# A change to a kernel

A Trainium2 kernel in raw Bass. Each change is traced through the code before it is run; then its result is given, and at the end why.

## The inputs

The reference program's inputs, by name, type and shape:

~~~text
L0_attn_a_x: float32 [8, 512, 256]
L0_attn_a_Wq: float32 [256, 256]
L0_attn_a_bq: float32 [256]
L0_attn_a_Wk: float32 [256, 256]
L0_attn_a_bk: float32 [256]
L0_attn_a_Wv: float32 [256, 256]
L0_attn_a_bv: float32 [256]
L0_attn_a_Wo: float32 [256, 256]
L0_attn_a_bo: float32 [256]
L0_attn_b_scale1: float32 [256]
L0_attn_b_scale2: float32 [256]
L0_attn_b_wq: float32 [256, 256]
L0_attn_b_wk: float32 [256, 256]
L0_attn_b_wv: float32 [256, 256]
L0_attn_b_wg1: float32 [16, 256]
L0_attn_b_bg1: float32 [16]
L0_attn_b_wg2: float32 [256, 16]
L0_attn_b_bg2: float32 [256]
L0_attn_b_wog: float32 [256, 256]
L0_attn_b_bog: float32 [256]
L0_attn_b_wo: float32 [256, 256]
L0_attn_b_w_gate: float32 [1024, 256]
L0_attn_b_w_up: float32 [1024, 256]
L0_attn_b_w_down: float32 [256, 1024]
L0_ffn_router_w: float32 [16, 256]
L0_ffn_router_b: float32 [16]
L0_ffn_w1: float32 [1024, 256]
L0_ffn_b1: float32 [1024]
L0_ffn_w2: float32 [256, 1024]
L0_ffn_b2: float32 [256]
~~~

## The kernel

This version passes the check below. Parts that the changes do not touch are left out, as marked.

~~~python
from contextlib import ExitStack
import concourse.bass as bass
from concourse import mybir
ALU = mybir.AluOpType
ACT = mybir.ActivationFunctionType
AX_X = mybir.AxisListType.X
F32 = mybir.dt.float32
F32R = mybir.dt.float32r
BF16 = mybir.dt.bfloat16
P = 128
B, L, D = 8, 512, 256
H, DH = 16, 16
NC = D // P
NT = L // P
HU = P // DH
NPAIR = HU // 2
NMS = NPAIR * NT
HG = 4
OR = DH + 1
KEEP = max(1, min(L, int(0.6 * L)))
DROP = L - KEEP
# ... lines 22 to 26 left out
QS = 0.25
PASSES = ((0, 0), (0, 1), (1, 0))
VZ_STRIDE = 1160
PT_BUFS = 4
DVE_LINKS = 18
DVE_LINKS_B = 50
# ... lines 33 to 39 stand in the diff
def tasks_of(b_last, g):
    if not b_last:
        return TASKS[g]
    return [t for t in TASKS[g] if t in (("V", "O0", "mx", "O1") if g == 0 else ("O0", "O1"))]
def per_batch(kinds):
    return sum(t in kinds for g in (0, 1) for t in TASKS[g])
def constant_wait(eng, const):
    eng.wait_ge(const["ready"], const["count"])
class Link:
    def __init__(self, eng, sem, const):
        self.eng, self.sem, self.const, self.base, self.n = eng, sem, const, 0, 0
    def __call__(self, ins, alone=False):
        ins.then_inc(self.sem, 1)
        self.n += 1
        self.eng.wait_ge(self.sem, self.base + self.n)
# ... lines 55 to 57 left out
    def enter(self, i, per):
        self.start, self.per = self.n + self.base, per
        self.base, self.n = self.start + per * i, 0
    def leave(self, times):
        assert self.n == self.per, (self.n, self.per)
# ... lines 63 to 68 stand in the diff
    xT_lo = sb("xT_lo", [P, NC, L], F32R)
    xT_parts = (xT_hi, xT_lo)
    q_st = [sb(f"q_st{i}", [P, NPAIR, L], F32R) for i in range(2)]
# ... lines 72 to 77 stand in the diff
    mx = sb("mx", [P, NT, HU], F32)
    ksum = sb("ksum", [P, 2], F32)
    kmean = sb("kmean", [P, HU], F32)
    kmean_w = [sb(f"kmean_w{i}", [P, P], F32R) for i in range(2)]
    mean_sb = [sb(f"mean{i}", [HU, L], F32) for i in range(2)]
    m_hi = sb("m_hi", [HU, L], F32R)
    m_lo = sb("m_lo", [HU, L], F32R)
    sp_u = sb("sp_u", [HU, L], F32)
    spars = sb("spars", [P, L], F32)
    race = sb("race", [P, PADS + L], F32)
# ... lines 88 to 94 stand in the diff
    ve = sb("ve", [P, NT], F32)
    rstd = sb("rstd", [P, NT], F32)
    stage = [oa[:, NC * n:NC * (n + 1), :] for n in range(3)]
    w_q = [sb(f"wq_a{i}", [P, NC, D], F32R) for i in range(2)]
    w_k = [sb(f"wk_a{i}", [P, NC, D], F32R) for i in range(2)]
    w_o = [sb(f"wo_a{i}", [P, NC, D], F32R) for i in range(2)]
    w_v = sb("wv_a", [P, NC, D], F32)
# ... lines 102 to 104 left out
    bv_all = sb("bv_all", [P, D], F32)
    bo_all = sb("bo_all", [P, D], F32)
# ... lines 107 to 109 left out
    o_bank, misc = bank[6], bank[7]
    w_in, w_ready = sem("w_in"), sem("w_ready")
    stage_in = [sem(f"stage_in{n}") for n in range(3)]
    x_loaded, x_next, xn_ready = sem("x_loaded"), sem("x_next"), sem("xn_ready")
    var_ready, rstd_ready = sem("var_ready"), sem("rstd_ready")
# ... lines 115 to 120 stand in the diff
    sT_done, exp_done, pT_free = sem("sT_done"), sem("exp_done"), sem("pT_free")
    oT_ready = sem("oT_ready")
    task_done, task_free = sem("task_done"), sem("task_free")
    m_ready, m_in, sp_in = sem("m_ready"), sem("m_in"), sem("sp_in")
    sp_out = sem("sp_out")
    sel_ready, selT_done, selT_ready = sem("sel_ready"), sem("selT_done"), sem("selT_ready")
    pool_init, dve_init = sem("pool_init"), sem("dve_init")
    dve_link = sem("dve_link")
# ... lines 129 to 133 left out
    def sp(eng):
        ld = lambda out, in_, s: eng.dma_start(out, in_).then_inc(s, 16)
        ld(x_in[:, :, :], dram["x"][0].rearrange("(t p) c -> p t c", p=P), x_loaded)
        for n, name in enumerate(("Wq", "Wk", "Wo")):
            ld(stage[n], dram[name].rearrange("(c p) n -> p c n", p=P), stage_in[n])
# ... lines 139 to 152 stand in the diff
                for r, src in enumerate((m_hi, m_lo)):
                    at = 64 * e + 3 * DH + r
                    ld(q_st[buf][at:at + 1, :, :].bitcast(F32), src[e::2, :].bitcast(F32), m_in)
            ld(dram["spars"][bass.ds(w * HU, HU), :], sp_u[:, :], sp_out)
        eng.wait_ge(dve_init, 2)
        for w in range(2):
# ... lines 159 to 177 stand in the diff
        step(B - 1, 0, True)
        step(B - 1, 1, True)
        eng.wait_ge(sp_out, 16 * 2 * B)
        ld(spars[:, :], dram["spars"][:, :], sp_in)
    def pool(eng):
# ... lines 183 to 185 left out
        g.affine_select(out=head_of[:, :], in_=head_of[:, :], compare_op=ALU.is_ge, fill=0.0,
                        base=0, pattern=[[-DH, HU]], channel_multiplier=1).then_inc(pool_init, 1)
        eng.wait_ge(pool_init, 2)
        g.affine_select(out=head_of[:, :], in_=head_of[:, :], compare_op=ALU.is_ge, fill=0.0,
                        base=DH - 1, pattern=[[DH, HU]], channel_multiplier=-1).then_inc(pool_init, 1)
# ... lines 191 to 194 left out
        for buf in range(2):
            g.memset(vz[buf][:, :, :], 0.0).then_inc(pool_init, 1)
        eng.wait_ge(pool_init, 5)
        for buf in range(2):
            for gr in range(HU // HG):
                at = gr * HG * P + DH
                ones = vz[buf][:, :, at:at + HG * (P + OR)].rearrange("p t (h c) -> p t h c", c=P + OR)
                last = g.memset(ones[:, :, :, 0:1], 1.0)
        last.then_inc(pool_init, 1)
        g.memset(q_st[1][:, :, :].bitcast(F32), 0.0).then_inc(pool_init, 1)
        g.memset(k_st[1][:, :, :].bitcast(F32), 1.0).then_inc(pool_init, 1)
        with eng.Fori(0, B - 1) as b:
# ... lines 207 to 209 left out
    def dve(eng):
        v = nc.vector
        link = Link(eng, dve_link, const)
        def layer_norm(i):
            if isinstance(i, int):
# ... lines 215 to 223 left out
            v.tensor_scalar(ve[:, :], mv[:, :, 1], LN_EPS, None, ALU.add).then_inc(var_ready, 1)
# ... lines 225 to 231 left out
            c = no
            eng.wait_ge(xT_ready, i + 1)
            link(v.tensor_copy(xT_hi[:, c, :], xT[:, c, :]))
            v.tensor_tensor(xT_lo[:, c, :], xT[:, c, :], xT_hi[:, c, :].bitcast(F32),
                            ALU.subtract).then_inc(xT_split, 1)
# ... lines 237 to 244 stand in the diff
            link(v.tensor_reduce(ksum[:, 0:1], misc[:, :], AX_X, ALU.add))
            link(v.tensor_tensor(ksum[:, 1:2], ksum[:, 0:1], bkL[:, g:g + 1], ALU.add))
            link(v.tensor_scalar(kmean[:, :], head_of[:, :], ksum[:, 1:2], 1.0 / L, ALU.mult, ALU.mult))
            link(v.tensor_copy(kmean_w[0][:, 0:HU], kmean[:, :]))
            v.tensor_tensor(kmean_w[1][:, 0:HU], kmean[:, :], kmean_w[0][:, 0:HU].bitcast(F32),
                            ALU.subtract).then_inc(kmean_ready, 1)
        def values(g, no):
            eng.wait_ge(task_done, no + 1)
            for gr in range(HU // HG):
                at = gr * HG * P
                out = vz[g][:, :, at:at + HG * (P + OR)].rearrange(
                    "p t (h c) -> p t h c", c=P + OR)[:, :, :, 0:DH]
                cols = slice(gr * HG * DH, (gr + 1) * HG * DH)
                src = misc[:, :].rearrange("p (t c) -> p t c", t=NT)[:, :, cols].rearrange(
                    "p t (h d) -> p t h d", d=DH)
                bias = bv_all[:, g * P:(g + 1) * P][:, cols].rearrange("p (h d) -> p h d", d=DH)
                last = v.tensor_tensor(out, src, bias.unsqueeze(1).to_broadcast([P, NT, HG, DH]), ALU.add)
# ... lines 262 to 266 left out
        def maxima(w, no, par):
            eng.wait_ge(task_done, no + 1)
            if not (isinstance(w, int) and w == 0):
                eng.wait_ge(m_in, 64 * w)
                eng.wait_ge(sp_out, 16 * w)
            link(v.tensor_scalar(m_hi[:, :], misc[0:HU, :], -1.0, None, ALU.mult))
            v.scalar_tensor_tensor(m_lo[:, :], misc[0:HU, :], -1.0, m_hi[:, :].bitcast(F32),
                                   ALU.mult, ALU.subtract)
            eng.wait_ge(mean_ready, w + 1)
            v.tensor_tensor(sp_u[:, :], misc[0:HU, :], mean_sb[par][:, :],
                            ALU.subtract).then_inc(m_ready, 1)
        def outputs(b, g, gr, no):
            eng.wait_ge(task_done, no + 1)
            src = misc[:, 0:NT * HG * OR].rearrange("p (t h c) -> p t h c", t=NT, h=HG)
            link(v.reciprocal(rden[:, :, :], src[:, :, :, DH]))
            at = g * P + gr * HG * DH
            out = oa[:, bass.ts(b, NT), at:at + HG * DH].rearrange("p t (h d) -> p t h d", h=HG)
            v.tensor_tensor(out, src[:, :, :, 0:DH],
                            rden[:, :, :].unsqueeze(3).to_broadcast([P, NT, HG, DH]),
# ... lines 286 to 292 left out
        v.memset(k_st[0][:, :, :].bitcast(F32), 1.0).then_inc(dve_init, 1)
# ... lines 294 to 296 left out
        v.tensor_scalar(bkL[:, :], bk[:, :], float(L), None, ALU.mult)
# ... lines 298 to 301 left out
        v.memset(q_st[0][:, :, :].bitcast(F32), 0.0).then_inc(dve_init, 1)
        for t in kmean_w:
            v.memset(t[:, :].bitcast(F32), 0.0)
        eng.wait_ge(pool_init, 3)
        low(0, 0, 0)
        low(1, 0, 0)
        v.memset(rden[:, :, :], 1.0).then_inc(pT_free, PT_BUFS)
        v.memset(mean_sb[1][:, :], 0.0).then_inc(exp_done, 1)
        v.memset(m_hi[:, :].bitcast(F32), 0.0).then_inc(oT_ready, 1)
        v.memset(sp_u[:, :], 0.0).then_inc(task_free, 1)
# ... lines 312 to 322 stand in the diff
        def step(b, g, last):
            u = 2 * b + g
            n = 0
            todo = tasks_of(last, g)
            for m in range(NMS):
# ... lines 328 to 334 left out
                for t in todo:
# ... lines 336 to 338 left out
                    if t == "V":
                        values(1 - g, no).then_inc(v_ready, 1)
                    elif t[0] == "X":
                        split_x(int(t[1]), 2 * (b + 1) + int(t[1]))
                    elif t in "QK":
                        low("QK".index(t), u + 2, g)
                    elif t[0] == "O":
                        outputs(b, g, int(t[1]), no)
                    elif t == "mx":
# ... lines 348 to 351 left out
        with eng.Fori(0, B - 1) as b:
# ... lines 353 to 355 left out
            link.leave(B - 1)
        step(B - 1, 0, True)
        step(B - 1, 1, True)
# ... lines 359 to 368 left out
    def act(eng):
        a = nc.scalar
        a.dma_start(bq[:, :], dram["bq"]).then_inc(w_in, 16)
        a.dma_start(bk[:, :], dram["bk"]).then_inc(w_in, 16)
        def x_out(c, no):
            eng.wait_ge(task_done, no + 1)
            a.activation(xT[:, c, :], misc[:, :], ACT.Copy).then_inc(xT_ready, 1)
# ... lines 376 to 385 stand in the diff
            a.activation(mean_sb[par][:, :], misc[0:HU, :], ACT.Copy).then_inc(mean_ready, 1)
        def o_out(u, gr):
            eng.wait_ge(pT_free, PT_BUFS + NMS * u + NMS // 2 * (gr + 1))
            a.activation(oT[gr][:, :], o_bank[:, :], ACT.Copy).then_inc(oT_ready, 1)
        def exps(u, m):
# ... lines 391 to 402 left out
        def step(b, g, last):
            u = 2 * b + g
            todo = tasks_of(last, g)
            for m in range(NMS):
                exps(u, m)
                for t in todo:
# ... lines 409 to 413 left out
                    elif t in "QK":
                        high("QK".index(t), u + 2, g, no)
                    elif t == "mean":
                        mean_out(g, no)
                    elif t[0] == "O":
                        o_out(u, int(t[1]))
        with eng.Fori(0, B - 1) as b:
            step(b, 0, False)
            step(b, 1, False)
        step(B - 1, 0, True)
        step(B - 1, 1, True)
    def pe(eng):
        t_ = nc.tensor
        def x_task(c):
            for t in range(NT):
                last = t_.transpose(misc[:, t * P:(t + 1) * P], xn[:, t, c * P:(c + 1) * P], ident[:, :])
            last.then_inc(task_done, 1)
        def qk_task(which, g):
            w = (w_q, w_k)[which]
            n = 0
            for c in range(NC):
                for i, k in PASSES:
                    last = t_.matmul(misc[:, :], w[i][:, c, g * P:(g + 1) * P], xT_parts[k][:, c, :],
                                     start=n == 0, stop=n == NC * len(PASSES) - 1)
                    n += 1
            last.then_inc(task_done, 1)
        def v_task(g):
            for t in range(NT):
                for c in range(NC):
# ... lines 443 to 451 stand in the diff
            for t in range(NT):
                last = t_.transpose(misc[0:HU, t * P:(t + 1) * P], mx[:, t, :], ident[:, :])
            last.then_inc(task_done, 1)
        def o_task(gr):
            n = HG * OR
            for t in range(NT):
                last = t_.transpose(misc[:, t * n:(t + 1) * n], oT[gr][0:n, t * P:(t + 1) * P],
                                    ident[0:n, 0:n])
            last.then_inc(task_done, 1)
        def scores(n, i, buf):
            j, qt = divmod(i, NT)
            if not (isinstance(n, int) and n == 0):
                eng.wait_ge(max_done, n)
            for e in range(2):
                last = t_.matmul(bank[e][:, :],
                                 q_st[buf][64 * e:64 * e + 3 * DH, j, qt * P:(qt + 1) * P],
                                 k_st[buf][64 * e:64 * e + 3 * DH, j, :], start=True, stop=True)
            last.then_inc(s_done, 1)
        def scores_T(m, buf):
            j, kt = divmod(m, NT)
            for e in range(2):
                last = t_.matmul(bank[2 + 2 * (m % 2) + e][:, :],
                                 k_st[buf][64 * e:64 * e + 64, j, kt * P:(kt + 1) * P],
                                 q_st[buf][64 * e:64 * e + 64, j, :], start=True, stop=True)
            last.then_inc(sT_done, 1)
        def products(m, g):
            j, kt = divmod(m, NT)
            half = NMS // 2
            for e in range(2):
                h = 2 * j + e
                last = t_.matmul(o_bank[:, :], vz[g][:, kt, h * P:(h + 1) * P], pT[m % PT_BUFS][:, e, :],
# ... lines 483 to 489 left out
        eng.wait_ge(xT_ready, 2)
        eng.wait_ge(w_ready, 1)
        eng.wait_ge(xT_split, 2)
        qk_task(0, 0)
        eng.wait_ge(w_ready, 2)
# ... lines 495 to 515 stand in the diff
        mx_task()
        eng.wait_ge(m_in, 64)
        scores_T(0, 0)
        def step(b, g, last):
            u = 2 * b + g
            n = 0
            todo = tasks_of(last, g)
            for m in range(NMS):
                count = 0 if last and g == 1 else SCORES_AT[m]
                for k in range(count):
# ... lines 526 to 532 stand in the diff
                    scores_T(m + 1, g)
                elif not (last and g == 1):
                    eng.wait_ge(exp_done, NMS * u + m + 1)
                    eng.wait_ge(m_in, 64 * (u + 2))
                    scores_T(0, 1 - g)
                if m != NMS - 1:
# ... lines 539 to 542 left out
                if m == 0:
                    eng.wait_ge(v_ready, u + 1)
                if m % (NMS // 2) == 0:
                    eng.wait_ge(oT_ready, 2 * u + m // (NMS // 2) + 1)
                products(m, g)
                if m == NMS - 1:
# ... lines 549 to 555 stand in the diff
            u = 2 * b + g
            todo = tasks_of(last, g)
            at = todo.index(t)
            prev = todo[at - 1] if at else "O1"
            if prev[0] == "O":
                eng.wait_ge(task_free, 2 * u + (2 if at else 1))
            elif prev == "V":
                eng.wait_ge(v_ready, u + 2)
            elif prev == "X0":
                eng.wait_ge(xT_ready, 2 * (b + 1) + 1)
            elif prev == "X1":
                eng.wait_ge(xT_ready, 2 * (b + 1) + 2)
            elif prev == "Q":
                eng.wait_ge(lo_ready, 2 * (u + 2) + 1)
            elif prev == "K":
                eng.wait_ge(kmean_ready, u + 3)
            elif prev == "mean":
                eng.wait_ge(mean_ready, u + 3)
            elif prev == "mx":
# ... lines 575 to 577 left out
            elif t[0] == "X":
                if t == "X0":
                    eng.wait_ge(xn_ready, b + 2)
                x_task(int(t[1]))
            elif t in "QK":
                eng.wait_ge(xT_split, 2 * (b + 2))
# ... lines 584 to 590 stand in the diff
            else:
                gr = int(t[1])
                eng.wait_ge(oT_ready, 2 * u + gr + 2)
                o_task(gr)
        eng.wait_ge(m_ready, 1)
        with eng.Fori(0, B - 1) as b:
            step(b, 0, False)
            step(b, 1, False)
        step(B - 1, 0, True)
        step(B - 1, 1, True)
        eng.wait_ge(sel_ready, 1)
        for t in range(NT):
            last = t_.transpose(bank[0][:, t * P:(t + 1) * P], sel[:, t * P:(t + 1) * P], ident[:, :])
        last.then_inc(selT_done, 1)
    return locals()
def project(nc, dram, sb, ps, sem, const, A):
    xi = [A["x_in"], sb("x_in2", [P, NT, D], F32)]
    om = [A["xn"], sb("xn2", [P, NT, D], F32)]
    hi = [A["xT_hi"], sb("xT_hi2", [P, NC, L], F32R)]
    lo = [A["xT_lo"], sb("xT_lo2", [P, NC, L], F32R)]
    oa, selT, bo_all, w_o, ident = A["oa"], A["selT"], A["bo_all"], A["w_o"], const["ident"]
    x_in, x_biased = sem("p_x_in"), sem("p_x_biased")
    masked, tr_done, hi_ready, lo_ready = sem("p_masked"), sem("p_tr_done"), sem("p_hi"), sem("p_lo")
    prod_done, x1_ready, x1_out = sem("p_prod"), sem("p_x1_ready"), sem("p_x1_out")
    def sp(eng):
        with eng.Fori(0, B // 2) as i:
# ... lines 617 to 622 left out
        eng.wait_ge(x1_out, 32 + 16 * B)
    def pool(eng):
        with eng.Fori(0, B // 2) as i:
            for p in range(2):
                eng.wait_ge(x_in, 32 * (i + 1))
                nc.gpsimd.tensor_tensor(xi[p][:, :, :], xi[p][:, :, :],
                                        bo_all[:, :].unsqueeze(1).to_broadcast([P, NT, D]),
                                        ALU.add).then_inc(x_biased, 1)
    def dve(eng):
        v = nc.vector
        v.memset(const["tiny"][:, 0:1], 0.0).then_inc(x1_out, 32)
        with eng.Fori(0, B // 2) as i:
            for p in range(2):
                b = 2 * i + p
                v.tensor_tensor(om[p][:, :, :].rearrange("p t (h d) -> p t h d", h=H),
                                oa[:, bass.ts(b, NT), :].rearrange("p t (h d) -> p t h d", h=H),
                                selT[:, :, bass.ts(b, H)].unsqueeze(3).to_broadcast([P, NT, H, DH]),
                                ALU.mult).then_inc(masked, 1)
            for p in range(2):
                b = 2 * i + p
                for c in range(NC):
                    eng.wait_ge(hi_ready, NC * b + c + 1)
                    v.tensor_tensor(lo[p][:, c, :], ps[:, 2 * p + c, :], hi[p][:, c, :].bitcast(F32),
                                    ALU.subtract).then_inc(lo_ready, 1)
            for p in range(2):
# ... lines 648 to 650 left out
                for k in range(2):
                    rows = xi[p][:, 2 * k:2 * k + 2, :]
                    last = v.tensor_tensor(rows, ps[:, 4 + 2 * p + k, :].rearrange("p (t c) -> p t c", t=2),
                                           rows, ALU.add)
                last.then_inc(x1_ready, 1)
    def act(eng):
        with eng.Fori(0, B // 2) as i:
            for p in range(2):
                for c in range(NC):
                    eng.wait_ge(tr_done, NC * (2 * i + p) + c + 1)
                    nc.scalar.activation(hi[p][:, c, :], ps[:, 2 * p + c, :], ACT.Copy).then_inc(hi_ready, 1)
    def pe(eng):
        t_ = nc.tensor
        eng.wait_ge(A["selT_ready"], 1)
        with eng.Fori(0, B // 2) as i:
            for p in range(2):
                eng.wait_ge(masked, 2 * i + p + 1)
                for c in range(NC):
                    for t in range(NT):
                        last = t_.transpose(ps[:, 2 * p + c, t * P:(t + 1) * P],
                                            om[p][:, t, c * P:(c + 1) * P], ident[:, :])
                    last.then_inc(tr_done, 1)
            for p in range(2):
                eng.wait_ge(lo_ready, NC * (2 * i + p + 1))
                for t in range(NT):
                    n = 0
                    for c in range(NC):
                        for a, w in PASSES:
                            last = t_.matmul(ps[:, 4 + 2 * p + t // 2, (t % 2) * D:(t % 2 + 1) * D],
                                             (hi, lo)[a][p][:, c, t * P:(t + 1) * P], w_o[w][:, c, :],
# ... lines 681 to 684 left out
PB = L // 8
NBLK = L // PB
T8 = B
# ... lines 688 to 706 left out
def block_part(nc, dram, sb, ps, sem, const):
# ... lines 708 to 710 left out
    w1, w2 = two("w1", [P, NC, HID]), two("w2", [P, NM, D])
    w_gate, w_up, w_down = two("w_gate", [P, NC, HID]), two("w_up", [P, NC, HID]), two("w_down", [P, NM, D])
    w_q, w_k, w_v, w_og, w_o = (two(n, [P, NC, D]) for n in ("wq_b", "wk_b", "wv_b", "wog_b", "wo_b"))
    w_r, w_g1, w_g2 = two("w_r", [P, NC, P]), two("w_g1", [P, NC, P]), two("w_g2", [P, D])
    b1, bg2, s1, s2 = sb("b1", [P, NM], F32), sb("bg2", [P, NC], F32), sb("s1", [P, NC], F32), sb("s2", [P, NC], F32)
    rb, bg1 = sb("rb", [NE, 1], F32), sb("bg1", [NE, 1], F32)
    b2_all, bog_all = sb("b2_all", [P, D], F32), sb("bog_all", [P, D], F32)
    expand = sb("expand", [P, HID], BF16)
    head_sum = sb("head_sum", [P, P], F32)
    x = [sb(f"x{s}", [P, NT, D], F32) for s in range(2)]
    tok = [sb(f"tok{s}", [P, NT, D], F32) for s in range(2)]
    xT = [two(f"xT_b{s}", [P, NC, L]) for s in range(2)]
    hf = [[sb(f"hf{s}{k}", [P, L], F32) for k in range(2)] for s in range(2)]
    h = [[[sb(f"h{s}{k}{a}", [P, L], F32R) for a in range(2)] for k in range(2)] for s in range(2)]
    maskT = [sb(f"maskT{s}", [P, L], BF16) for s in range(2)]
# ... lines 726 to 735 left out
    y = sb("y", [P, NT, D], F32)
    oT = sb("oT_b", [P, NC, L], F32)
    sq_rows = oT[:, :, :].rearrange("p a (b c) -> p (a b) c", c=D)
    gT = two("gT", [P, L])
    mu, var, rs = (sb(n, [P, NT * H], F32) for n in ("mu", "var", "rs"))
    rinv = sb("rinv", [P, NT], F32)
    qT, kT, vT, aT = (sb(n, [P, NC, L], F32) for n in ("qT", "kT", "vT", "aT"))
    og = kT[:, :, :].rearrange("p a (b c) -> p (a b) c", c=D)
    pr = [sb(f"pr{c}", [P, L], F32) for c in range(NC)]
    w = hf[0][1]
    stage = [t[:, :, :].rearrange("p a b -> p (a b)") for t in (qT, vT)]
    def site(name, *kinds):
        return {k: sem(f"{name}_{k}") for k in kinds}
    tr_kinds = ("src", "tr", "hi", "lo")
    ffn_kinds = ("dm", "var", "rstd", "biased", "rt", "lt", "lg", "mk", "mt", "mtb", "up", "relu", "hh", "hl", "dn", "out") + tr_kinds
    F = [site("ffn0", *ffn_kinds), site("ffn1", *ffn_kinds)]
    Z = site("z", "var", "rstd", "ss", "rn", "ghs", "out", "cv", "og", "ogb", "ogs", *tr_kinds)
    R = site("rec", "kd", "pr", "hs", "w")
    O = site("o", "os", "ot", "var", "rs", "wo", *tr_kinds)
    G = site("g", "dm", "pd", "xy", "ss", "rn", "gate", "silu", "up", "hh", "hl", "dn", "out", *tr_kinds)
    ACC = [0, 4]
    RING = [2, 6]
    x_in, x_out = sem("b_x_in"), sem("b_x_out")
    stage_in = [sem(f"b_stage_in{k}") for k in range(2)]
    stage_hi, stage_lo = sem("b_stage_hi"), sem("b_stage_lo")
    small_in, b_init = sem("b_small_in"), sem("b_init")
    b_cleared = sem("b_cleared")
    dve_link = sem("b_dve_link")
# ... lines 764 to 771 left out
    for name, ws in (("wq", w_q), ("wk", w_k), ("wv", w_v), ("wog", w_og), ("wo", w_o)):
        pieces.append((dram[name].rearrange("(c p) n -> p c n", p=P), NC * D, [t[:, :, :] for t in ws]))
    for name, ws in (("rw", w_r), ("wg1", w_g1)):
        pieces.append((dram[name].rearrange("(c p) n -> p c n", p=P), NC * NE, [t[:, :, 0:NE] for t in ws]))
    pieces.append((dram["wg2"], D, [t[0:NE, :] for t in w_g2]))
    def staged(n):
        src, cols, ws = pieces[n]
# ... lines 779 to 785 left out
    def sp(eng):
# ... lines 787 to 789 left out
        for n, (src, _, _) in enumerate(pieces):
            if n >= 2:
                eng.wait_ge(stage_lo, n - 1)
            ld(staged(n), src, stage_in[n % 2])
# ... lines 794 to 812 left out
    def pool(eng):
# ... lines 814 to 819 left out
        for out, base, pattern, mult in (
                (expand[:, :], 0, [[1, HID]], -HID // NE), (expand[:, :], HID // NE - 1, [[-1, HID]], HID // NE),
                (hs3, 0, [[-DH, HU], [0, DH]], 1), (hs3, DH - 1, [[DH, HU], [0, DH]], -1)):
# ... lines 823 to 829 left out
        def power(src, dst, half, wait, done, i):
            eng.wait_ge(wait, i + 1)
            g.tensor_tensor(dst, src, half, ALU.pow).then_inc(done, 1)
        def std(s, S, i):
            power(ve[s][:, :], rstd[s][:, :], minus_half[:, 0:NT], S["var"], S["rstd"], i)
        def ffn_ln(i, s):
            std(s, F[s], i)
            eng.wait_ge(F[s]["src"], i + 1)
            g.tensor_tensor(x[s][:, :, :], x[s][:, :, :], b2_all[:, :].unsqueeze(1).to_broadcast([P, NT, D]),
                            ALU.add).then_inc(F[s]["biased"], 1)
# ... lines 840 to 849 left out
        def hand_over(i):
            if not (isinstance(i, int) and i == 0):
                eng.wait_ge(F[1]["out"], i)
            g.tensor_tensor(x[1][:, :, :], x[0][:, :, :], y[:, :, :], ALU.add).then_inc(G["xy"], 1)
        def low_h(i, s, m, S, done):
            eng.wait_ge(S[done], NM * i + m + 1)
            hi, lo = h[s][m % 2]
            g.tensor_tensor(lo[:, :], hf[s][m % 2][:, :], hi[:, :].bitcast(F32), ALU.subtract).then_inc(S["hl"], 1)
        parts = {"f0.ln": lambda i: ffn_ln(i, 0), "f1.ln": lambda j: ffn_ln(j, 1), "z.ln": lambda i: std(0, Z, i),
                 "z.rms": lambda i: power(ve[0][:, :], rstd[0][:, :], plus_half[:, 0:NT], Z["ss"], Z["rn"], i),
                 "o.rms": out_rms, "o.x": hand_over}
        for t in range(T8 - 1):
            parts[f"rec{t}"] = lambda i, t=t: rec(i, t + 1)
        for m in range(NM):
            parts[f"f0.m{m}"] = lambda i, m=m: low_h(i, 0, m, F[0], "relu")
            parts[f"f1.m{m}"] = lambda j, m=m: low_h(j, 1, m, F[1], "relu")
            parts[f"g.m{m}"] = lambda j, m=m: low_h(j, 1, m, G, "hh")
        run(eng, parts)
    def run(eng, parts, link=None, per=0):
        for name in STREAM0:
            if name in parts:
                parts[name](0)
        with eng.Fori(1, NBLK) as i:
            if link:
                link.enter(i - 1, per)
            for name in MERGED:
                if name in parts:
                    parts[name](i if name in STREAM0 else i - 1)
            if link:
                link.leave(NBLK - 1)
        for name in STREAM1:
            if name in parts:
                parts[name](NBLK - 1)
    def dve(eng):
# ... lines 884 to 897 left out
        def layer_norm(i, s, out, S):
# ... lines 899 to 904 left out
            v.tensor_scalar(ve[s][:, :], mv[s][:, :, 1], LN_EPS, None, ALU.add).then_inc(S["var"], 1)
# ... lines 906 to 910 left out
        def rms_norm(i, squares, out, S):
            link(v.tensor_tensor(squares, y[:, :, :], y[:, :, :], ALU.mult))
            v.tensor_reduce(ve[0][:, :], squares, AX_X, ALU.add).then_inc(S["ss"], 1)
            eng.wait_ge(S["rn"], i + 1)
            link(v.tensor_scalar(ve[0][:, :], rstd[0][:, :], float(D) ** -0.5, RMS_EPS, ALU.mult, ALU.add))
# ... lines 916 to 918 left out
            last.then_inc(S["src"], 1)
        def low(i, s, S, scale=None):
            for c in range(NC):
                eng.wait_ge(S["hi"], NC * i + c + 1)
                v.scalar_tensor_tensor(xT[s][1][:, c, :], ps[:, RING[s] + c, :],
                                       1.0 if scale is None else scale[:, c:c + 1],
                                       xT[s][0][:, c, :].bitcast(F32), ALU.mult, ALU.subtract).then_inc(S["lo"], 1)
        def add_down(i, s, S, out=None):
            out = out or x[s]
            eng.wait_ge(S["dm"], NM * (i + 1))
            for k in range(2):
                rows = x[s][:, 2 * k:2 * k + 2, :]
                last = v.tensor_tensor(out[:, 2 * k:2 * k + 2, :],
                                       ps[:, ACC[s] + k, :].rearrange("p (t c) -> p t c", t=2), rows, ALU.add)
            return last
        def ffn_ln(i, s):
            if s == 0:
                eng.wait_ge(x_in, 32 * (i + 1))
                if not isinstance(i, int):
                    eng.wait_ge(x_out, 32 * i)
            layer_norm(i, s, tok[s], F[s]).then_inc(F[s]["src"], 1)
        def choose(i, s):
            S = F[s]
# ... lines 942 to 961 left out
        def f1_end(j):
            eng.wait_ge(F[1]["biased"], j + 1)
            if isinstance(j, int):
# ... lines 965 to 981 left out
        def rec(i, t):
# ... lines 983 to 985 left out
            for s in (2 * t, 2 * t + 1):
# ... lines 987 to 997 left out
                last = v.tensor_reduce(out, w[:, 0:PB * (t + 1)].rearrange("p (s n) -> p n s", n=PB), AX_X, ALU.add)
# ... lines 999 to 1002 left out
        def og_out(i):
            eng.wait_ge(O["os"], i + 1)
            for k in range(2):
                eng.wait_ge(Z["og"], 2 * i + k + 1)
                last = v.tensor_tensor(og[:, 2 * k:2 * k + 2, :],
                                       ps[:, ACC[0] + k, :].rearrange("p (t c) -> p t c", t=2),
                                       bog_all[:, :].unsqueeze(1).to_broadcast([P, 2, D]), ALU.add)
            last.then_inc(Z["ogb"], 1)
        tokh = tok[0][:, :, :].rearrange("p t (h d) -> p (t h) d", d=DH)
        def o_mean(i):
            for k in range(2):
                eng.wait_ge(O["ot"], 2 * i + k + 1)
                last = v.tensor_reduce(mu[:, 2 * k * H:2 * (k + 1) * H],
                                       ps[:, ACC[0] + k, :].rearrange("p (g d) -> p g d", d=DH), AX_X, ALU.add)
            link(last)
            link(v.tensor_scalar(mu[:, :], mu[:, :], 1.0 / DH, None, ALU.mult))
            for k in range(2):
                part = slice(2 * k * H, 2 * (k + 1) * H)
                last = v.tensor_tensor(tokh[:, part, :], ps[:, ACC[0] + k, :].rearrange("p (g d) -> p g d", d=DH),
                                       mu[:, part].unsqueeze(2).to_broadcast([P, 2 * H, DH]), ALU.subtract)
            link(last)
        def o_ln(i):
            sqh = sq_rows.rearrange("p t (h d) -> p (t h) d", d=DH)
            link(v.tensor_tensor(sqh, tokh, tokh, ALU.mult))
            link(v.tensor_reduce(var[:, :], sqh, AX_X, ALU.add))
            v.tensor_scalar(var[:, :], var[:, :], 1.0 / DH, LN_EPS, ALU.mult, ALU.add).then_inc(O["var"], 1)
# ... lines 1029 to 1034 left out
            link(v.scalar_tensor_tensor(rs[:, :], mu[:, :], 1.5, rs[:, :], ALU.add, ALU.mult))
            v.tensor_tensor(tokh, tokh, rs[:, :].unsqueeze(2).to_broadcast([P, NT * H, DH]),
                            ALU.mult).then_inc(O["src"], 1)
        def o_add(i):
            for k in range(2):
                eng.wait_ge(O["wo"], 2 * i + k + 1)
                rows = y[:, 2 * k:2 * k + 2, :]
                last = v.tensor_tensor(rows, ps[:, ACC[0] + k, :].rearrange("p (t c) -> p t c", t=2), rows, ALU.add)
            link(last)
        def o_rms(i):
            if not (isinstance(i, int) and i == 0):
                eng.wait_ge(F[1]["tr"], NC * i)
            rms_norm(i, sq_rows, tok[1], G)
        def gated(j, m):
            eng.wait_ge(G["silu"], NM * j + m + 1)
            eng.wait_ge(G["up"], NM * j + m + 1)
            buf = hf[1][m % 2][:, :]
            v.tensor_tensor(buf, ps[:, RING[1] + 1, :], buf, ALU.mult).then_inc(G["pd"], 1)
# ... lines 1053 to 1055 left out
            v.tensor_copy(h[1][m % 2][0][:, :], buf).then_inc(G["hh"], 1)
        parts = {"f0.ln": lambda i: ffn_ln(i, 0), "f0.T": lambda i: low(i, 0, F[0]), "f0.lg": lambda i: choose(i, 0),
                 "f0.end": f0_end, "z.ln": lambda i: link(layer_norm(i, 0, y, Z)),
                 "z.rms": lambda i: rms_norm(i, tok[0][:, :, :], tok[0], Z), "z.T": lambda i: low(i, 0, Z, s1),
                 "z.o0": gate_in, "og": og_out, "o.mean": o_mean, "o.ln": o_ln, "o.T": lambda i: low(i, 0, O),
                 "o.wo": o_add, "o.rms": o_rms, "g.T": lambda j: low(j, 1, G, s2),
                 "g.end": g_end, "f1.ln": lambda j: ffn_ln(j, 1),
                 "f1.T": lambda j: low(j, 1, F[1]), "f1.lg": lambda j: choose(j, 1), "f1.end": f1_end}
        for t in range(T8):
            parts[f"rec{t}"] = lambda i, t=t: rec(i, t)
        for m in range(NM):
            parts[f"g.m{m}"] = lambda j, m=m: gated(j, m)
        eng.wait_ge(b_init, 6)
        eng.wait_ge(b_cleared, 1)
        run(eng, parts, link, DVE_LINKS_B)
    def act(eng):
# ... lines 1072 to 1077 left out
        def high(i, s, S, scale=None):
            for c in range(NC):
                eng.wait_ge(S["tr"], NC * i + c + 1)
                out, src = xT[s][0][:, c, :], ps[:, RING[s] + c, :]
                if scale is None:
                    a.activation(out, src, ACT.Copy).then_inc(S["hi"], 1)
                else:
                    a.activation(out, src, ACT.Identity, scale=scale[:, c:c + 1]).then_inc(S["hi"], 1)
        def logits(i, s):
            eng.wait_ge(F[s]["rt"], i + 1)
            a.activation(logT[s], ps[0:NE, RING[s], :], ACT.Identity, bias=rb[:, :]).then_inc(F[s]["lt"], 1)
# ... lines 1089 to 1091 left out
        def relu(i, s, m):
# ... lines 1093 to 1095 left out
            src, bias = ps[:, RING[s] + m % 2, :], b1[:, m:m + 1]
            a.activation(hf[s][m % 2][:, :], src, ACT.Relu, bias=bias)
            if m >= 2:
                eng.wait_ge(F[s]["dm"], NM * i + m - 1)
            a.activation(h[s][m % 2][0][:, :], src, ACT.Relu, bias=bias).then_inc(F[s]["relu"], 1)
        def projection(i, n):
            eng.wait_ge(Z["out"], NOUT * i + n + 1)
            src = ps[:, RING[0] + n % 2, :]
            if n == 0:
                ins = a.activation(hf[0][0][0:NE, :], src[0:NE, :], ACT.Silu, bias=bg1[:, :])
            elif n < 7:
                c, k = divmod(n - 1, 3)
                ins = a.activation((kT, qT, vT)[k][:, c, :], src, ACT.Copy)
            else:
                ins = a.activation(aT[:, n - 7, :], src, ACT.Sigmoid, bias=bg2[:, n - 7:n - 6], scale=1.0 / GATE_TEMP)
# ... lines 1111 to 1122 left out
        parts = {"z.T": lambda i: high(i, 0, Z, s1), "og": og_silu, "o.ln": deviation, "o.T": lambda i: high(i, 0, O),
                 "g.T": lambda j: high(j, 1, G, s2)}
        for s in range(2):
            parts[f"f{s}.T"] = lambda i, s=s: high(i, s, F[s])
            parts[f"f{s}.rt"] = lambda i, s=s: logits(i, s)
            parts[f"f{s}.mk"] = lambda i, s=s: mask_out(i, s)
            for m in range(NM):
                parts[f"f{s}.m{m}"] = lambda i, s=s, m=m: relu(i, s, m)
        for n in range(NOUT):
            parts[f"z.o{n}"] = lambda i, n=n: projection(i, n)
        for m in range(NM):
            parts[f"g.m{m}"] = lambda j, m=m: silu(j, m)
        eng.wait_ge(b_init, 6)
        eng.wait_ge(small_in, 16 * NSMALL)
        run(eng, parts)
    def pe(eng):
        t_ = nc.tensor
        def transposed(i, s, S):
            eng.wait_ge(S["src"], i + 1)
            for c in range(NC):
                for t in range(NT):
                    last = t_.transpose(ps[:, RING[s] + c, t * P:(t + 1) * P], tok[s][:, t, c * P:(c + 1) * P],
                                        ident[:, :])
                last.then_inc(S["tr"], 1)
        def channels(bank, ws, m, s, close=True):
            n = 0
            for c in range(NC):
                for a, k in PASSES:
                    last = t_.matmul(ps[:, bank, :], ws[a][:, c, m * P:(m + 1) * P], xT[s][k][:, c, :],
# ... lines 1152 to 1154 left out
        def rows(ws, done):
            for t in range(NT):
                n = 0
                for c in range(NC):
                    for a, k in PASSES:
                        last = t_.matmul(ps[:, ACC[0] + t // 2, (t % 2) * D:(t % 2 + 1) * D],
# ... lines 1161 to 1163 left out
                if t % 2:
                    last.then_inc(done, 1)
        def down(i, s, m, ws, S):
            eng.wait_ge(S["hl"], NM * i + m + 1)
            for t in range(NT):
                for n, (a, k) in enumerate(PASSES):
                    last = t_.matmul(ps[:, ACC[s] + t // 2, (t % 2) * D:(t % 2 + 1) * D],
# ... lines 1171 to 1174 left out
        def router(i, s):
            eng.wait_ge(F[s]["lo"], NC * (i + 1))
            channels(RING[s], w_r, 0, s).then_inc(F[s]["rt"], 1)
        def logits(i, s):
            constant_wait(eng, const)
            eng.wait_ge(F[s]["lt"], i + 1)
            for t in range(NT):
                last = t_.transpose(ps[:, RING[s] + 1, t * NE:(t + 1) * NE], logT[s][:, t * P:(t + 1) * P],
                                    ident[0:NE, 0:NE])
            last.then_inc(F[s]["lg"], 1)
        def masks(i, s):
            eng.wait_ge(F[s]["mk"], i + 1)
            for t in range(NT):
                last = t_.transpose(ps[0:NE, RING[s], t * P:(t + 1) * P], mask[s][:, t, :], ident[:, :])
            last.then_inc(F[s]["mt"], 1)
        def ffn(i, s, m):
# ... lines 1191 to 1196 left out
            t_.matmul(ps[:, bank, :], expand[:, m * P:(m + 1) * P], maskT[s][:, :],
# ... lines 1198 to 1201 left out
        def projection(i, n):
            if n == 0:
                eng.wait_ge(Z["lo"], NC * (i + 1))
# ... lines 1205 to 1213 left out
            for k, (a, b) in enumerate(PASSES):
                last = t_.matmul(ps[:, bank, :], w_g2[a][:, c * P:(c + 1) * P], gT[b][:, :],
                                 start=k == 0, stop=k == len(PASSES) - 1)
            last.then_inc(Z["out"], 1)
        def rec(i, t):
            for s in (2 * t, 2 * t + 1):
# ... lines 1220 to 1223 left out
                t_.matmul(ps[:, RING[0] + c, 0:PB * (t + 1)], head_sum[:, :], pr[c][:, 0:PB * (t + 1)],
# ... lines 1225 to 1227 left out
        def o_back(i):
            eng.wait_ge(O["os"], i + 1)
            eng.wait_ge(Z["ogb"], i + 1)
            for t in range(NT):
                for c in range(NC):
                    at = (t % 2) * D + c * P
                    last = t_.transpose(ps[:, ACC[0] + t // 2, at:at + P], oT[:, c, t * P:(t + 1) * P], ident[:, :])
                if t % 2:
                    last.then_inc(O["ot"], 1)
        def o_wo(i):
            eng.wait_ge(O["lo"], NC * (i + 1))
            rows(w_o, O["wo"])
        def gated(j, m):
            if m == 0:
                eng.wait_ge(G["lo"], NC * (j + 1))
# ... lines 1243 to 1250 left out
        parts = {"z.T": lambda i: transposed(i, 0, Z), "o.mean": o_back, "o.T": lambda i: transposed(i, 0, O),
                 "o.wo": o_wo, "g.T": lambda j: transposed(j, 1, G), "g.end": lambda j: down(j, 1, NM - 1, w_down, G)}
        for s in range(2):
            parts[f"f{s}.T"] = lambda i, s=s: transposed(i, s, F[s])
            parts[f"f{s}.rt"] = lambda i, s=s: router(i, s)
            parts[f"f{s}.lg"] = lambda i, s=s: logits(i, s)
            parts[f"f{s}.mk"] = lambda i, s=s: masks(i, s)
            parts[f"f{s}.end"] = lambda i, s=s: down(i, s, NM - 1, w2, F[s])
            for m in range(NM):
                parts[f"f{s}.m{m}"] = lambda i, s=s, m=m: ffn(i, s, m)
        for n in range(NOUT):
            parts[f"z.o{n}"] = lambda i, n=n: projection(i, n)
        for t in range(T8):
            parts[f"rec{t}"] = lambda i, t=t: rec(i, t)
        for m in range(NM):
            parts[f"g.m{m}"] = lambda j, m=m: gated(j, m)
# ... lines 1267 to 1269 left out
        run(eng, parts)
    return locals()
def build(nc, dram):
    ctx = ExitStack()
    with ctx:
        sb = lambda name, shape, dt: ctx.enter_context(nc.sbuf_tensor(name, shape, dt))
        sem = lambda name: ctx.enter_context(nc.semaphore(name))
        ps = ctx.enter_context(nc.psum_tensor("ps", [P, 8, 512], F32))
# ... lines 1278 to 1280 left out
        const_ready = sem("const_ready")
        tiny = sb("tiny", [P, 2], F32)
        const = {"ident": ident, "minus_half": minus_half, "plus_half": plus_half, "ready": const_ready, "count": 5, "tiny": tiny}
        arena = ExitStack()
        sb_a = lambda name, shape, dt: arena.enter_context(nc.sbuf_tensor(name, shape, dt))
        with arena:
            A = attention(nc, ctx, dram, sb_a, ps, sem, const)
            A2 = project(nc, dram, sb_a, ps, sem, const, A)
        const["a_done"] = (A2["x1_out"], 32 + 16 * B)
        second = lambda name, shape, dt: ctx.enter_context(nc.sbuf_tensor(name, shape, dt))
        BB = block_part(nc, dram, second, ps, sem, const)
        block = ctx.enter_context(nc.Block())
# ... lines 1293 to 1336 left out
def kernel(**inputs):
# ... lines 1338 to 1343 left out
    for key, name in _NAMES.items():
# ... lines 1345 to 1347 left out
        elif key in _COLUMNS:
            a = a.reshape(-1, P).T
        elif key in _ONE_COLUMN:
# ... lines 1351 to 1354 left out
    out = nc.dram_tensor("out_dram", (B, L, D), F32, kind="ExternalOutput").ap()
# ... lines 1356 to 1364 left out
~~~

## The check

Each version is built for the chip and then run in the instruction-level simulator with its race detector on. The run must end, and the outputs must be finite and agree with the reference within bounds. A version can fail by a data race, a semaphore race, a deadlock, NaN or inf, wrong values, a read of memory that it has not written, or a refusal by the build. The simulator fills memory that was never written with NaN and refuses most reads of bytes that still belong to an earlier tile.

## Change 1, to the kernel above

~~~diff
--- before.py
+++ after.py
@@ -33,7 +33,6 @@
 TASKS = [["V", "X0", "X1", "Q", "K", "O0", "mean", "mx", "O1"],
          ["V", "Q", "K", "O0", "mean", "mx", "O1"]]
 TASKS_FIRST = ["X0", "X1", "Q0", "K0", "mean0", "V", "Q1", "K1", "mean1", "mx"]
-FIRST_AT = {"Q1": 13, "K1": 14, "mean1": 15}
 AT = {"V": 1, "X0": 3, "X1": 4, "Q": 6, "K": 7, "O0": 8, "mean": 9, "mx": 13, "O1": 15}
 SCORES_AT = [1, 1, 2, 1, 1, 2, 1, 1, 2, 1, 1, 2, 0, 0, 0, 0]
 assert sum(SCORES_AT) == NMS
@@ -63,6 +62,10 @@
         self.base, self.n = self.start + self.per * times, 0
 def attention(nc, ctx, dram, sb, ps, sem, const):
     x_in = sb("x_in", [P, NT, D], F32)
+    with ExitStack() as own:
+        own.enter_context(nc.sbuf_tensor("oa_first", [P, 2 * NT, D], F32))
+        first = [own.enter_context(nc.sbuf_tensor(f"first{n}", [P, L], F32R)) for n in range(4)]
+    oa = sb("oa", [P, B * NT, D], F32)
     xn = sb("xn", [P, NT, D], F32)
     xT = sb("xT", [P, NC, L], F32)
     xT_hi = sb("xT_hi", [P, NC, L], F32R)
@@ -72,6 +75,8 @@
     k_st = [sb(f"k_st{i}", [P, NPAIR, L], F32R) for i in range(2)]
     qk_hi = [sb(n, [P, L], F32R) for n in ("q_hi", "k_hi")]
     qk_lo = [sb(n, [P, L], F32R) for n in ("q_lo", "k_lo")]
+    def parts_of(w):
+        return (first[0:2], first[2:4]) if isinstance(w, int) and w == 1 else (qk_hi, qk_lo)
     vz = [sb(f"vz{i}", [P, NT, VZ_STRIDE], F32) for i in range(2)]
     pT = [sb(f"pT{i}", [P, 2, L], F32) for i in range(PT_BUFS)]
     oT = [sb(f"oT{i}", [P, L], F32) for i in range(2)]
@@ -88,7 +93,6 @@
     top8 = sb("top8", [P, 8], F32)
     sel = sb("sel", [P, L], F32)
     selT = sb("selT", [P, NT, P], F32)
-    oa = sb("oa", [P, B * NT, D], F32)
     rden = sb("rden", [P, NT, HG], F32)
     stat = sb("stat", [P, NT, 6], F32)
     mv = sb("mv", [P, NT, 2], F32)
@@ -115,6 +119,7 @@
     xT_ready, xT_split = sem("xT_ready"), sem("xT_split")
     hi_ready, lo_ready = sem("hi_ready"), sem("lo_ready")
     st_in = [sem(f"st_in{j}") for j in range(NPAIR)]
+    st_first = [sem(f"st_first{j}") for j in range(NPAIR)]
     kmean_ready, mean_ready = sem("kmean_ready"), sem("mean_ready")
     v_ready = sem("v_ready")
     s_done, max_done = sem("s_done"), sem("max_done")
@@ -139,14 +144,16 @@
         ld(w_v[:, :, :], dram["Wv"].rearrange("(c p) n -> p c n", p=P), w_in)
         ld(bv_all[:, :], dram["bv"].partition_broadcast(P), w_in)
         ld(bo_all[:, :], dram["bo"].partition_broadcast(P), w_in)
-        def stack(pairs, buf):
+        def stack(w, pairs, buf):
+            hi, lo = parts_of(w)
+            done = st_first if isinstance(w, int) and w == 0 else st_in
             for j in pairs:
-                for parts, dst in (((qk_hi[0], qk_hi[0], qk_lo[0]), q_st[buf]),
-                                   ((qk_hi[1], qk_lo[1], qk_hi[1]), k_st[buf])):
+                for parts, dst in (((hi[0], hi[0], lo[0]), q_st[buf]),
+                                   ((hi[1], lo[1], hi[1]), k_st[buf])):
                     for r, src in enumerate(parts):
                         for e in range(2):
                             ld(dst[64 * e + DH * r:64 * e + DH * r + DH, j, :].bitcast(F32),
-                               src[(2 * j + e) * DH:(2 * j + e + 1) * DH, :].bitcast(F32), st_in[j])
+                               src[(2 * j + e) * DH:(2 * j + e + 1) * DH, :].bitcast(F32), done[j])
         def m_rows(w, buf):
             eng.wait_ge(m_ready, w + 1)
             for e in range(2):
@@ -159,19 +166,20 @@
             if w:
                 eng.wait_ge(pool_init, 8)
             eng.wait_ge(lo_ready, 2 * w + 2)
-            stack(range(NPAIR), w)
+            stack(w, range(NPAIR // 2 if w else NPAIR), w)
         m_rows(0, 0)
+        stack(1, range(NPAIR // 2, NPAIR), 1)
         def step(b, g, last):
             u = 2 * b + g
             if not last:
                 eng.wait_ge(lo_ready, 2 * (u + 2) + 2)
                 eng.wait_ge(sT_done, NMS * u + NMS // 2)
-                stack(range(NPAIR // 2), g)
+                stack(u + 2, range(NPAIR // 2), g)
             if not (last and g == 1):
                 m_rows(u + 1, 1 - g)
             if not last:
                 eng.wait_ge(sT_done, NMS * u + NMS)
-                stack(range(NPAIR // 2, NPAIR), g)
+                stack(u + 2, range(NPAIR // 2, NPAIR), g)
         with eng.Fori(0, B - 1) as b:
             step(b, 0, False)
             step(b, 1, False)
@@ -237,8 +245,9 @@
         def low(which, w, g):
             bias = (bq, bk)[which]
             eng.wait_ge(hi_ready, 2 * w + which + 1)
-            v.scalar_tensor_tensor(qk_lo[which][:, :], misc[:, :], bias[:, g:g + 1],
-                                   qk_hi[which][:, :].bitcast(F32), ALU.add,
+            hi, lo = parts_of(w)
+            v.scalar_tensor_tensor(lo[which][:, :], misc[:, :], bias[:, g:g + 1],
+                                   hi[which][:, :].bitcast(F32), ALU.add,
                                    ALU.subtract).then_inc(lo_ready, 1)
             if which == 0:
                 return
@@ -312,11 +321,9 @@
         v.memset(race[:, 0:PADS], BIG)
         eng.wait_ge(pool_init, 6)
         values(0, TASKS_FIRST.index("V")).then_inc(v_ready, 1)
+        low(0, 1, 1)
+        low(1, 1, 1)
         for i in range(NMS):
-            if i == FIRST_AT["Q1"]:
-                low(0, 1, 1)
-            elif i == FIRST_AT["K1"]:
-                low(1, 1, 1)
             score_max(i, i)
         split_weight(2, w_o, 1.0)
         maxima(0, TASKS_FIRST.index("mx"), 0)
@@ -376,10 +383,10 @@
         def high(which, w, g, no):
             bias = (bq, bk)[which]
             eng.wait_ge(task_done, no + 1)
-            if which == 0 and not (isinstance(w, int) and w == 0):
+            if which == 0 and not isinstance(w, int):
                 for j in range(NPAIR):
-                    eng.wait_ge(st_in[j], 16 * 12 * w)
-            a.activation(qk_hi[which][:, :], misc[:, :], ACT.Identity,
+                    eng.wait_ge(st_in[j], 16 * 12 * (w - 1))
+            a.activation(parts_of(w)[0][which][:, :], misc[:, :], ACT.Identity,
                          bias=bias[:, g:g + 1]).then_inc(hi_ready, 1)
         def mean_out(par, no):
             eng.wait_ge(task_done, no + 1)
@@ -443,9 +450,9 @@
                     last = t_.matmul(misc[:, t * P:(t + 1) * P], xT[:, c, t * P:(t + 1) * P],
                                      w_v[:, c, g * P:(g + 1) * P], start=c == 0, stop=c == NC - 1)
             last.then_inc(task_done, 1)
-        def mean_task():
+        def mean_task(w):
             for n, (i, k) in enumerate(PASSES):
-                last = t_.matmul(misc[:, :], kmean_w[i][:, :], (qk_hi[0], qk_lo[0])[k][:, :],
+                last = t_.matmul(misc[:, :], kmean_w[i][:, :], parts_of(w)[k][0][:, :],
                                  start=n == 0, stop=n == len(PASSES) - 1)
             last.then_inc(task_done, 1)
         def mx_task():
@@ -495,21 +502,18 @@
         eng.wait_ge(lo_ready, 1)
         qk_task(1, 0)
         eng.wait_ge(kmean_ready, 1)
-        mean_task()
+        mean_task(0)
         eng.wait_ge(mean_ready, 1)
         v_task(0)
+        eng.wait_ge(v_ready, 1)
+        qk_task(0, 1)
+        eng.wait_ge(lo_ready, 3)
+        qk_task(1, 1)
+        eng.wait_ge(kmean_ready, 2)
+        mean_task(1)
         for i in range(NMS):
-            if i == FIRST_AT["Q1"]:
-                eng.wait_ge(v_ready, 1)
-                qk_task(0, 1)
-            elif i == FIRST_AT["K1"]:
-                eng.wait_ge(lo_ready, 3)
-                qk_task(1, 1)
-            elif i == FIRST_AT["mean1"]:
-                eng.wait_ge(kmean_ready, 2)
-                mean_task()
             if i % NT == 0:
-                eng.wait_ge(st_in[i // NT], 16 * 12)
+                eng.wait_ge(st_first[i // NT], 16 * 12)
             scores(i, i, 0)
         eng.wait_ge(mean_ready, 2)
         eng.wait_ge(max_done, NMS)
@@ -526,7 +530,7 @@
                     if k == 1:
                         continue
                     if n % NT == 0:
-                        eng.wait_ge(st_in[n // NT], 16 * 12 * (u + 2))
+                        eng.wait_ge(st_in[n // NT], 16 * 12 * (u + 1))
                     scores(NMS * (u + 1) + n, n, 1 - g)
                 if m < NMS - 1:
                     eng.wait_ge(exp_done, NMS * u + m + 1)
@@ -549,7 +553,7 @@
                     task(b, last, g, "O1")
                 if count == 2:
                     if (n + 1) % NT == 0:
-                        eng.wait_ge(st_in[(n + 1) // NT], 16 * 12 * (u + 2))
+                        eng.wait_ge(st_in[(n + 1) // NT], 16 * 12 * (u + 1))
                     scores(NMS * (u + 1) + n + 1, n + 1, 1 - g)
                 n += count
         def task(b, last, g, t):
@@ -584,7 +588,7 @@
                 qk_task("QK".index(t), g)
             elif t == "mean":
                 eng.wait_ge(kmean_ready, u + 3)
-                mean_task()
+                mean_task(u + 2)
             elif t == "mx":
                 eng.wait_ge(max_done, NMS * (u + 2))
                 mx_task()
~~~

### Trace

1. Hunks in order.
- `FIRST_AT` is deleted.
- Four F32R `[P, L]` tensors `first0..3` are allocated behind `oa_first` inside an `ExitStack` that closes at once. `oa` moves up to follow directly, so it reuses those bytes.
- `parts_of(w)` gives `first` for the int 1, else `qk_hi, qk_lo`.
- The old `oa` line goes, and four semaphores `st_first[j]` appear.
- `stack` takes `w`, picks its source by it, and signals `st_first` for the int 0, else `st_in`.
- SP now stacks pairs 0..1 of w=1 before `m_rows(0, 0)` and pairs 2..3 after.
- DVE `low` uses `parts_of`. The w=1 calls move ahead of the `score_max` loop.
- ACT `high` drops its wait for w=1 and waits `16 * 12 * (w - 1)` in the loop.
- PE `mean_task(w)` uses `parts_of`. Q1, K1 and mean1 move ahead of the first scores.
- PE `st_in` waits go from `(u + 2)` to `(u + 1)`; the first scores wait on `st_first`.

2. Allocation: which bytes of `oa` are `first`? `oa_first` is 2*4*256*4 = 8192 bytes per partition. Each `first` is 2048 bytes, 8192 together, ending at 16384. `oa` is 32*256*4 = 32768. With the address released when `own` closes, as the existing `with arena:` use also shows tensors used after their scope, `first` lies on `oa` rows 8..15, which are batches 2 and 3. The peak does not grow, since 16384 is below 32768. `stage` covers rows 0..5, inside `oa_first`, so weight staging and `split_weight(2, w_o, 1.0)` never touch `first`.

3. Can `outputs` at b=2 overwrite `first` while a DMA or matmul still reads it? `outputs` writes `bass.ts(b, NT)`: rows 0..3 at b=0, 4..7 at b=1, 8..11 at b=2. The DMA and matmul readers are `mean_task(1)` on PE and `stack(1, ...)` on SP. In step u=0 PE executes `eng.wait_ge(st_in[n // NT], 16 * 12 * (u + 1))` for j=0..3, which is 192 and covers all twelve w=1 DMAs of each pair. The `task_done` that DVE awaits at b=2 comes later on PE. Matmuls complete in program order, as the Trainium skill's TensorE page says. The overwrite is ordered.

4. Who writes `first` before its first read? ACT `high` writes `first[0]` and `first[1]`; DVE `low` writes `first[2]` and `first[3]` after `hi_ready` 3 and 4. SP waits `lo_ready` >= 2*1+2 = 4 before `stack(1, ...)`. `parts_of(1)[k][0]` is `first[0]` for k=0 and `first[2]` for k=1, the Q pair; `mean_task(1)` follows `kmean_ready` 2, which follows both. The tensors are F32R, written by the same instructions as before, so the matmul operand type is unchanged. The missing ACT wait at w=1 had guarded `qk_hi`, which w=1 no longer writes.

5. DMA counts. One `stack` pair issues 2*3*2 = 12 DMAs, 192 counts. `st_first[j]` ends at 192 from w=0 only, and the waits ask for 192. `st_in[j]` is 192 after w=1, 384 after w=2, 2880 after w=15. Step u scores w=u+1: u=0 asks 192, u=7 asks 1536 (w=8), u=14 asks 2880. Step 15 has `count` 0.

6. Could increments of w=u+2 fill a wait meant for w=u+1? SP issues pairs 0..1 of w=u+2 after `sT_done` >= 16u+8. PE reaches that with `scores_T(7)` at m=6. From `SCORES_AT`, n is 0 at m=0, 4 at m=3, 8 at m=6 and 12 at m=9, so `st_in[0]` and `st_in[1]` are waited before it. Pairs 2..3 need 16u+16, reached at m=14, after m=6 and m=9. ACT's wait in `high` also comes before any w=u+2 DMA, because those need `lo_ready` from that very `high`. All 192 of one round are therefore needed each time, which respects the DMA page's warning about intermediate values.

7. Reuse of `qk_hi`/`qk_lo`. At w=2 ACT waits `st_in` >= 192, which is w=1 and counts none of w=0's DMAs out of `qk_hi`. What orders those? PE waits `st_first[j]` for all j in the first scores loop before any step task, and ACT's `task_done` wait for the w=2 Q task follows. DVE's `low` then follows `hi_ready`. At w=3 the wait is 384, exactly w=2; at w=15 it is 2688, w=14. In the loop `b` is not an int, as the guards in `maxima` and `layer_norm` already distinguish, so `parts_of(u + 2)` gives `qk_*` and `stack` gives `st_in`.

8. The `misc` bank in the prologue. `qk_task(0, 1)` follows `v_ready` 1, after DVE read V. `qk_task(1, 1)` follows `lo_ready` 3; that `low` followed ACT's read. `mean_task(1)` follows `kmean_ready` 2, after `low` and the `ksum` reduction. `mx_task` follows `mean_ready` 2. The order X0, X1, Q0, K0, mean0, V, Q1, K1, mean1, mx still equals `TASKS_FIRST`, so indices passed to ACT hold. `kmean_w` is rewritten after `hi_ready` 4, hence after `mean_task(0)`.

9. Is there a cycle? DVE now runs `values`, both `low`, then `score_max`. PE runs V, Q1, K1, mean1, then scores. ACT's Q1/K1 need only `task_done` 7 and 8. SP's w=1 needs `pool_init` 8: 3 selects, 2 `vz`, 1 ones, 2 stacks make 8. `m_rows(0, 0)` needs `m_ready` 1 from `maxima`, which needs the w=0 scores only. Pairs 2..3 of w=1 come next, before PE's wait at m=6 of step 0, and SP does not wait on step 0 earlier. There is no cycle. ACT's prologue lines are left out; nothing printed there depends on the moved scores.

10. Destinations. `stack(1, ...)` writes `q_st[1]` and `k_st[1]` after the pool memsets. `stack(2, range(2), 0)` follows `sT_done` 8, after all w=0 scores and transposed scores of pairs 0..1. `DVE_LINKS` counts only the loop, and `enter` takes the prologue total as base, so moving `low` leaves it alone. Four more semaphores leave the visible total under the 256 on the core, of which some are reserved. The second phase's early waits are left out; its `a_done` count is the final `x1_out`, after every read of the moved `oa`.

11. Weighing. No fault was found. The riskiest new access is DVE writing `oa` rows 8..15 over `first`; it is closed by `eng.wait_ge(st_in[n // NT], 16 * 12 * (u + 1))` at u=0, followed by `task_done`. What remains is unseen code, the ACT prologue and the phase-two starts. The forecast is that the version passes.

Verdict before the run: it passes the check (chance of passing: 88 in 100).

### Result

The version passed the check.

## Why change 1 passed

A near version failed with a semaphore race:

~~~text
SemaphoreRace: SP (I-111) increments semaphore 115:st_in0 from 192 to 208 and is not ordered after PE (I-3358)'s wait for it >= 192, which can be met by SP (I-61) (incremented it to 16), SP (I-62) (incremented it to 32), SP (I-63) (incremented it to 48), SP (I-64) (incremented it to 64), SP (I-65) (incremented it to 80), SP (I-66) (incremented it to 96), SP (I-67) (incremented it to 112), SP (I-68) (incremented it to 128), SP (I-69) (incremented it to 144), SP (I-70) (incremented it to 160), SP (I-71) (incremented it to 176), SP (I-72) (incremented it to 192) and also by SP (I-62) (incremented it to 32), SP (I-63) (incremented it to 48), SP (I-64) (incremented it to 64), SP (I-65) (increment [cut]
~~~

From that version to this one:

~~~diff
--- before.py
+++ after.py
@@ -120,4 +120,5 @@
     hi_ready, lo_ready = sem("hi_ready"), sem("lo_ready")
     st_in = [sem(f"st_in{j}") for j in range(NPAIR)]
+    st_first = [sem(f"st_first{j}") for j in range(NPAIR)]
     kmean_ready, mean_ready = sem("kmean_ready"), sem("mean_ready")
     v_ready = sem("v_ready")
@@ -146,4 +147,5 @@
         def stack(w, pairs, buf):
             hi, lo = parts_of(w)
+            done = st_first if isinstance(w, int) and w == 0 else st_in
             for j in pairs:
                 for parts, dst in (((hi[0], hi[0], lo[0]), q_st[buf]),
@@ -152,5 +154,5 @@
                         for e in range(2):
                             ld(dst[64 * e + DH * r:64 * e + DH * r + DH, j, :].bitcast(F32),
-                               src[(2 * j + e) * DH:(2 * j + e + 1) * DH, :].bitcast(F32), st_in[j])
+                               src[(2 * j + e) * DH:(2 * j + e + 1) * DH, :].bitcast(F32), done[j])
         def m_rows(w, buf):
             eng.wait_ge(m_ready, w + 1)
@@ -384,5 +386,5 @@
             if which == 0 and not isinstance(w, int):
                 for j in range(NPAIR):
-                    eng.wait_ge(st_in[j], 16 * 12 * w)
+                    eng.wait_ge(st_in[j], 16 * 12 * (w - 1))
             a.activation(parts_of(w)[0][which][:, :], misc[:, :], ACT.Identity,
                          bias=bias[:, g:g + 1]).then_inc(hi_ready, 1)
@@ -512,5 +514,5 @@
         for i in range(NMS):
             if i % NT == 0:
-                eng.wait_ge(st_in[i // NT], 16 * 12)
+                eng.wait_ge(st_first[i // NT], 16 * 12)
             scores(i, i, 0)
         eng.wait_ge(mean_ready, 2)
@@ -529,5 +531,5 @@
                         continue
                     if n % NT == 0:
-                        eng.wait_ge(st_in[n // NT], 16 * 12 * (u + 2))
+                        eng.wait_ge(st_in[n // NT], 16 * 12 * (u + 1))
                     scores(NMS * (u + 1) + n, n, 1 - g)
                 if m < NMS - 1:
@@ -552,5 +554,5 @@
                 if count == 2:
                     if (n + 1) % NT == 0:
-                        eng.wait_ge(st_in[(n + 1) // NT], 16 * 12 * (u + 2))
+                        eng.wait_ge(st_in[(n + 1) // NT], 16 * 12 * (u + 1))
                     scores(NMS * (u + 1) + n + 1, n + 1, 1 - g)
                 n += count
~~~

The easiest place to break was the pair semaphore of the first two stacks. With Q1, K1 and mean1 moved ahead of the first scores, `lo_ready` can reach 4, and SP can issue `stack(1, ...)`, before PE has passed any first-scores wait. `done = st_first if isinstance(w, int) and w == 0 else st_in` keeps this right: only the twelve w=0 DMAs of a pair raise `st_first[j]`, and PE waits on it for 192.

The near version raised `st_in[j]` for both. Its message names PE's wait for 192 on `st_in0`, the increments of I-61 to I-72, and I-111's step from 192 to 208, which is likely the first w=1 DMA of pair 0. In the kernel before the change, Q1 ran at score 13, after PE's waits at scores 0, 4, 8 and 12, so those waits came before any w=1 DMA.

The deciding rule is that an increment which a wait does not count, but which can fill its count in place of the counted ones, must be ordered after that wait or after the increments that the wait counts; here I-111 is ordered after neither. The Trainium skill's DMA page gives the chip's reason: DMAs in flight on one semaphore can fill a count before the earlier data has landed. With w=0 counted apart, `(w - 1)` and `(u + 1)` restate the remaining totals.

The trace in hindsight. Step 5 decided it: "`st_first[j]` ends at 192 from w=0 only"; step 6 did the same for later rounds. Neither says that the moved Q1 and K1 let w=1 DMAs run before PE's first waits, and step 11 ranks the `oa` overwrite as riskier.

Step 9 is false in "needs the w=0 scores only": `maxima` awaits the `task_done` of `mx_task`, which follows `eng.wait_ge(mean_ready, 2)`, so w=1's mean is needed too. No cycle results, since mean1 waits on none of SP's stacks or `m_rows`. Its "3 selects" is a guess: two are printed, and the first `pool_init` unit is in left-out lines; the total of 8 stands.

The pass settles, for the simulator, the doubts about the ACT prologue and phase-two starts.

To carry over. When work is moved earlier so that a second round of DMAs can start before the first round's wait, and is not ordered after the first round's increments either, check that the two rounds do not raise the semaphore of that wait, and recount every later threshold if one round gets its own.
